# A change to a kernel

A Trainium2 kernel in raw Bass. Each change is traced through the code before it is run; then its result is given, and at the end why.

## The inputs

From the reference program:

~~~python
kernel_name = 'mk_xattn_ffn_d1_seqx_r8_f1d4cc'
~~~

The reference program's inputs, by name, type and shape:

~~~text
x: float32 [16, 64, 512]
ctx_4096: float32 [16, 64, 512]
fside_Bx32xSxS2_0: float32 [16, 32, 64, 64]
mask_BxSxS2_bk0: bool [16, 64, 64]
L0_xattn_Wq: float32 [512, 4096]
L0_xattn_Wk: float32 [512, 4096]
L0_xattn_Wv: float32 [512, 4096]
L0_xattn_Wo: float32 [4096, 512]
L0_ffn_base_W: float32 [512, 512]
L0_ffn_base_b: float32 [512]
L0_ffn_router_W: float32 [15, 512]
L0_ffn_router_b: float32 [15]
L0_ffn_A: float32 [8, 16, 512]
L0_ffn_B: float32 [8, 512, 16]
L0_ffn_expert_map: int32 [15]
~~~

## The kernel

This version passes the check below. Parts that the changes do not touch are left out, as marked.

~~~python
from contextlib import ExitStack
import concourse.bass as bass
from concourse import mybir
F32 = mybir.dt.float32
F32R = mybir.dt.float32r
U32 = mybir.dt.uint32
U8 = mybir.dt.uint8
I32 = mybir.dt.int32
ALU = mybir.AluOpType
ACT = mybir.ActivationFunctionType
AX = mybir.AxisListType
P = 128
B, S, D, H, DH = 16, 64, 512, 32, 128
T = B * S
NT = T // P
DC = D // P
HALF = T // 2
# ... lines 18 to 28 left out
TW = {2: 1, 3: 0, 4: 2, 6: 3}
RAW = {0: (0, 0), 1: (1, 0), 5: (1, 1)}
NV, NK, NQ = 16, 16, 16
NBLK = NV + NK + NQ
NSET = 4 + NK + NQ
QA = NV + NK
def wset(n):
# ... lines 36 to 50 stand in the diff
RB = 11
BASE = 16512
def xattn_ffn(nc, x, ctx_in, bias_in, mask_in, Wq, Wk, Wv, Wo, base_W, base_b, router_W, router_b,
# ... lines 54 to 68 left out
    with ExitStack() as stack:
        def at(name, offset, shape, dt=F32):
            return nc.alloc_sbuf_tensor_at(name, shape, dt, offset=BASE + offset)
        def bank(name):
            return stack.enter_context(nc.psum_tensor(name, [P, 512], F32))
        def sem(name):
            return stack.enter_context(nc.semaphore(name))
        R0 = 0
        co_hi = at("co_hi", R0, [P, 7, 2, HALF], F32R)
        co_lo = at("co_lo", R0 + 28672, [P, 7, 2, HALF], F32R)
# ... lines 79 to 100 left out
        wv_hi = at("wv_hi", R1, [P, 7, 2, HALF], F32R)
        wv_lo = at("wv_lo", R1 + 28672, [P, 7, 2, HALF], F32R)
# ... lines 103 to 114 left out
        ctx = at("ctx", R3, [P, NT, D])
        y = at("y", R3, [P, NT, D])
        R4 = 145408
        wv_raw = at("wv_raw", R4, [P, DC, 2 * HALF])
        madd = at("madd", R4, [P, NB, S])
        bias = [at(f"bias{i}", R4 + 2048 * (1 + i), [P, NB, S]) for i in range(2)]
        sc = at("sc", R4 + 6144, [P, NB, S])
        pr = [at(f"pr{i}", R4 + 8192 + 2048 * i, [P, NB, S]) for i in range(2)]
        pT = at("pT", R4 + 12288, [P, NT, S])
        wk_raw = [at(f"wk_raw{i}", R4 + 16384 + 4096 * i, [P, DC, 2 * DH]) for i in range(2)]
# ... lines 125 to 130 stand in the diff
        twv = at("twv", R5, [P, 4, 2, HALF])
        twk = at("twk", R5, [P, 4, 2, DH])
        xn = at("xn", R5 + 4096, [P, NX, D])
# ... lines 134 to 141 left out
        hwT_lo = at("hwT_lo", R6 + 1024, [P, 2, P], F32R)
        xn2 = at("xn2", R6 + 8192, [P, NX, D])
        R7 = R6 + 16384
# ... lines 145 to 150 stand in the diff
        some = at("some", r7, [P, NB])
        mx = at("mx", r7 + 32, [P, NB])
        sm = at("sm", r7 + 64, [P, NB])
# ... lines 154 to 161 left out
        pP = [bank("pP0"), bank("pP1")]
# ... lines 163 to 175 left out
        def first_turn(j):
            return (pS, pO[0])[j % 2]
        def second_turn(j):
            return (pT_, pO[1])[j % 2]
        ld_ctx = [sem(f"ld_ctx{i}") for i in range(NT)]
        ld_x = [sem(f"ld_x{i}") for i in range(NT)]
        ld_v0 = [[sem(f"ld_v0_{r}{c}") for c in range(2)] for r in range(2)]
        ld_wv = sem("ld_wv")
        ld_wk = [sem("ld_wk0"), sem("ld_wk1")]
        ld_wo, ld_k, ld_v = sem("ld_wo"), sem("ld_k"), sem("ld_v")
        ld_bias = [sem("ld_bias0"), sem("ld_bias1")]
        ld_mask, ld_small, ld_ffn = sem("ld_mask"), sem("ld_small"), sem("ld_ffn")
        put = [[sem(f"put{i}_{n}") for n in range(4)] for i in range(2)]
        stored = sem("stored")
        made0, made, mask_made, msk, sel_made = sem("made0"), sem("made"), sem("mask_made"), sem("msk"), sem("sel_made")
        warmed = sem("warmed")
        ln_step, ve_made, rstd_made, xn_made = sem("ln_step"), sem("ve_made"), sem("rstd_made"), sem("xn_made")
        shift_made, xn2_made = sem("shift_made"), sem("xn2_made")
        turned, turned_hi, turned_lo = sem("turned"), sem("turned_hi"), sem("turned_lo")
# ... lines 195 to 201 stand in the diff
        c1_made, u_made, v_made = sem("c1_made"), sem("u_made"), sem("v_made")
        c11_made, c12_made, c21_made, c22_made = sem("c11_made"), sem("c12_made"), sem("c21_made"), sem("c22_made")
        wo_h, wo_l = sem("wo_h"), sem("wo_l")
        bias_made, s_full, s_read = sem("bias_made"), sem("s_full"), sem("s_read")
        sm_step, sub_made, exp_made, p_made = sem("sm_step"), sem("sub_made"), sem("exp_made"), sem("p_made")
        t_full, t_made = sem("t_full"), sem("t_made")
        o_full, o_hi, o_lo = sem("o_full"), sem("o_hi"), sem("o_lo")
        y_full, y_added = sem("y_full"), sem("y_added")
        fw_full, fw_hi, fw_lo = sem("fw_full"), sem("fw_hi"), sem("fw_lo")
        g_full, r_step, lg_made, ex_made, hw_made = (sem("g_full"), sem("r_step"), sem("lg_made"),
                                                     sem("ex_made"), sem("hw_made"))
        hwT_full, hwT_h, hwT_l = sem("hwT_full"), sem("hwT_h"), sem("hwT_l")
        yb_made, f_full, out_made = sem("yb_made"), sem("f_full"), sem("out_made")
# ... lines 215 to 228 left out
        def raw_block(w, r, c):
            raw, width = raw_of(w)
            return raw[:, 2 * r:2 * r + 2, c * width:(c + 1) * width]
        def tw_of(w):
            return twv if w < 4 else twk
        def w_source(w, slot):
            return tw_of(w)[:, TW[slot], :, :] if slot in TW else raw_block(w, *RAW[slot])
        def w_part(w, part):
            return ((wv_hi, wv_lo) if w < 4 else (wk_hi, wk_lo))[part]
        def a_part(j, part):
            return ((co_hi, co_lo) if j < 4 else (xo_hi, xo_lo))[part]
        def tile_cols(j):
            return slice(j % 4 * P, (j % 4 + 1) * P)
        def piece(n, i):
            if n < QA:
                return stage[n % 2][i][:, :]
            return q[:, i % 2, i // 2 * HALF:(i // 2 + 1) * HALF]
# ... lines 246 to 251 left out
        def wait_raw(eng, w, *blocks):
            if w == 0:
                for r, c in blocks:
                    eng.wait_ge(ld_v0[r][c], 16)
            elif w < 4:
                eng.wait_ge(ld_wv, 16 * w)
            else:
                eng.wait_ge(ld_wk[w % 2], 16 * ((w - 4) // 2 + 1))
# ... lines 260 to 270 left out
        def _(sp):
# ... lines 272 to 274 left out
            def load_ctx(t):
                sp.dma_start(ctx[:, t, :], ctx_d[:, t, :]).then_inc(ld_ctx[t], 16)
# ... lines 277 to 287 left out
            def load_bias(h):
                for f in range(2):
                    for i in range(2):
                        sp.dma_start(bias[h % 2][64 * f:64 * f + 64, i::2, :], bias_d[f, i, h]
                                     ).then_inc(ld_bias[h % 2], 16)
            def load_wo(i):
                sp.dma_start(wo_raw[:, :, :], wo_d[:, 2 * i:2 * i + 2, :]).then_inc(ld_wo, 16)
            def load_k(i):
                sp.dma_start(k[:, :, :], k_hbm[2 * i:2 * i + 2].rearrange("h p t -> p h t")).then_inc(ld_k, 16)
# ... lines 297 to 299 left out
            def store(n, i, made_):
                sp.wait_ge(made_, n + 1)
# ... lines 302 to 305 left out
                sp.dma_start(dst, stage[n % 2][i][:, :]).then_inc(put[n % 2][i], 16)
            load_ctx(0)
            load_wv0(0, 0)
            load_ctx(1)
# ... lines 310 to 317 stand in the diff
            for n in range(QA + 1):
                if n == QA:
                    for i in range(4):
                        sp.wait_ge(put[0][i], 16 * QA // 2)
# ... lines 322 to 328 left out
                if 0 < n:
                    store(n - 1, 2, c21_made)
                if n < QA:
                    store(n, 3, c22_made)
                if n in (0, 4, 8):
# ... lines 334 to 352 stand in the diff
            load_wk(22)
            sp.wait_ge(prod, DONE[QA - 1, 4])
            sp.dma_start(bb[:, :], base_b.partition_broadcast(P)).then_inc(ld_small, 16)
            sp.dma_start(rb[:, :], router_b.partition_broadcast(P)).then_inc(ld_small, 16)
            sp.dma_start(mapi[:, :], emap.partition_broadcast(P)).then_inc(ld_small, 16)
            for i in range(NP):
                if i + 23 < NSET:
                    load_wk(i + 23)
                if i + 1 < NP:
                    sp.wait_ge(s_read, 2 * i + 1)
                    load_bias(2 * i + 2)
                    sp.wait_ge(s_full, 2 * i + 2)
                    load_k(i + 1)
                    sp.wait_ge(s_read, 2 * i + 2)
                    load_bias(2 * i + 3)
                    sp.wait_ge(wo_l, i + 1)
                    load_wo(i + 1)
# ... lines 370 to 376 stand in the diff
                    for o in range(DC):
                        sp.dma_start(b_raw[:, o, :].rearrange("p (e r) -> p e r", e=E), b_d[:, o]
                                     ).then_inc(ld_ffn, 16)
            for t in range(NT):
                sp.wait_ge(out_made, t + 1)
                sp.dma_start(out_d[:, t, :], y[:, t, :]).then_inc(stored, 16)
            sp.wait_ge(stored, 16 * NT)
        @block.gpsimd
        def _(pool):
# ... lines 386 to 395 left out
            def sums_of_b(w):
# ... lines 397 to 402 left out
                nc.gpsimd.tensor_tensor(tw[:, 0, :, :], raw_block(w, 1, 1), raw_block(w, 0, 1), ALU.subtract
                                        ).then_inc(tw_made, 1)
                pool.wait_ge(w_lo[2], w)
                pool.wait_ge(tw_made, 4 * w + 1)
                nc.gpsimd.tensor_tensor(tw[:, 1, :, :], tw[:, 0, :, :], raw_block(w, 0, 0), ALU.add
                                        ).then_inc(tw_made, 1)
                pool.wait_ge(w_lo[4], w)
                nc.gpsimd.tensor_tensor(tw[:, 2, :, :], raw_block(w, 0, 1), raw_block(w, 0, 0), ALU.subtract
                                        ).then_inc(tw_made, 1)
                pool.wait_ge(w_lo[6], w)
                pool.wait_ge(tw_made, 4 * w + 2)
                nc.gpsimd.tensor_tensor(tw[:, 3, :, :], raw_block(w, 1, 0), tw[:, 1, :, :], ALU.subtract
                                        ).then_inc(tw_made, 1)
            def add_mask(h):
# ... lines 417 to 437 stand in the diff
                if n >= NV - 1:
                    sums_of_b(wset(n + 1))
                if 16 <= n < 28 and n % 3 == 1:
# ... lines 441 to 445 left out
            def lower_wo(i):
                pool.wait_ge(wo_h, i + 1)
                hi, lo = wo[i % 2]
# ... lines 449 to 458 left out
            for t in range(NT):
                b = t % NX
                if t >= NX:
                    pool.wait_ge(xn2_made, t - NX + 1)
# ... lines 463 to 466 left out
            for t in range(NT):
                pool.wait_ge(xn2_made, t + 1)
                nc.gpsimd.tensor_tensor(y[:, t, :], y[:, t, :], bb[:, :], ALU.add).then_inc(yb_made, 1)
        @block.scalar
        def _(act):
            act.wait_ge(made0, 2)
# ... lines 473 to 479 stand in the diff
                act.wait_ge(prod, DONE[n, 6])
                if n >= 2:
                    act.wait_ge(c21_made, n - 1)
                nc.scalar.copy(u_s[n % 2][:, :], x_bank(n)[:, :]).then_inc(u_made, 1)
            def copy_v(n):
                act.wait_ge(prod, DONE[n, 5])
                if n >= 1:
                    act.wait_ge(c22_made, n)
                nc.scalar.copy(v_s[:, :], x_bank(n)[:, :]).then_inc(v_made, 1)
            def copy_c12(n):
                act.wait_ge(prod, DONE[n, 3])
                wait_piece(act, n, 1)
                nc.scalar.copy(piece(n, 1), x_bank(n)[:, :]).then_inc(c12_made, 1)
# ... lines 493 to 501 stand in the diff
                nc.scalar.copy(w_part(w, 0)[:, slot, :, :], w_source(w, slot)).then_inc(w_hi[slot], 1)
            def first_high(j):
# ... lines 504 to 540 stand in the diff
                    higher(w, 1)
                    copy_u(n)
                    higher(w, 2)
# ... lines 544 to 550 stand in the diff
                    higher(late, 6)
                    copy_c12(n)
                    higher(w, 5)
                    higher(w, 6)
                    break
                if w is not None:
                    higher(w, 1)
                if late is not None:
# ... lines 559 to 572 stand in the diff
                act.wait_ge(sub_made, h + 1)
                nc.scalar.activation(pr[h % 2][:, :, :], sc[:, :, :], ACT.Exp).then_inc(exp_made, 1)
            def turned_p(h):
                act.wait_ge(t_full, h + 1)
                nc.scalar.copy(pT[:, :, :], pT_[:, :].rearrange("p (j q) -> p j q", q=64)).then_inc(t_made, 1)
            def o_high(h):
                i, s = h // 2, h % 2
                for n in range(2):
                    act.wait_ge(o_full, 2 * h + n + 1)
                    if s == 0 and n == 0 and i >= 2:
                        act.wait_ge(y_full, NT * (i - 1))
                    nc.scalar.copy(of_parity(oT[i % 2][0], s, n), pO[n][:, :].rearrange("p (t q) -> p t q", q=S)
                                   ).then_inc(o_hi, 1)
            def wo_high(i):
                act.wait_ge(ld_wo, 16 * (i + 1))
                if i >= 2:
                    act.wait_ge(y_full, NT * (i - 1))
                nc.scalar.copy(wo[i % 2][0][:, :, :], wo_raw[:, :, :]).then_inc(wo_h, 1)
            def split_ffn(n):
# ... lines 592 to 595 left out
                else:
                    nc.scalar.copy(dst, src).then_inc(fw_hi, 1)
            for i in range(NP - 1):
# ... lines 599 to 604 stand in the diff
                if w is not None:
                    higher(w, 1)
                exp(2 * i + 1)
                turned_p(2 * i)
# ... lines 609 to 636 left out
            for n in range(DC, NFW):
                split_ffn(n)
            for i in range(NT + 1):
                if i < NT:
# ... lines 641 to 652 stand in the diff
                act.wait_ge(lg_made, n + 1)
                tiles = slice(n * NRB, (n + 1) * NRB)
                nc.scalar.activation(ex[:, tiles, :], lg[:, tiles, :], ACT.Exp).then_inc(ex_made, 1)
            for t in range(NT):
                act.wait_ge(hwT_full, t + 1)
                nc.scalar.copy(hwT_hi[:, t % 2, :], pTurn[t % 2][:, 0:P]).then_inc(hwT_h, 1)
        @block.vector
        def _(dve):
            def lower(dst, src, hi, done):
                nc.vector.tensor_tensor(dst, src, hi.bitcast(F32), ALU.subtract).then_inc(done, 1)
            def lower_w(w, slot):
                dve.wait_ge(w_hi[slot], w + 1)
                lower(w_part(w, 1)[:, slot, :, :], w_source(w, slot), w_part(w, 0)[:, slot, :, :], w_lo[slot])
            def make_c11(n):
                dve.wait_ge(prod, DONE[n, 2])
                dve.wait_ge(c1_made, n + 1)
                wait_piece(dve, n, 0)
                nc.vector.tensor_tensor(piece(n, 0), y_bank(n)[:, :], c1_s[:, :], ALU.add).then_inc(c11_made, 1)
            def make_c22(n):
                dve.wait_ge(prod, DONE[n, 7])
                dve.wait_ge(v_made, n + 1)
                wait_piece(dve, n, 3)
                nc.vector.tensor_tensor(piece(n, 3), y_bank(n)[:, :], v_s[:, :], ALU.add).then_inc(c22_made, 1)
            def make_c21(n):
                dve.wait_ge(prod, DONE[n, 4])
                wait_piece(dve, n, 2)
                nc.vector.tensor_tensor(piece(n, 2), y_bank(n)[:, :], u_s[n % 2][:, :], ALU.add).then_inc(c21_made, 1)
            def first_low(j):
                cols = tile_cols(j)
# ... lines 682 to 710 stand in the diff
            def aggregate(n):
                nc.vector.bn_aggr(mv[:, n % NX, :], st[:, n % NX, :]).then_inc(ln_step, 1)
            def plus_eps(n):
                b = n % NX
# ... lines 715 to 731 left out
                    plus_eps(m)
            def normalise(n):
                for m, t in ((2 * n, n), (2 * n + 1, n + 4)):
# ... lines 735 to 762 stand in the diff
                    lower_w(w, 0)
                    make_c11(n)
                    lower_w(w, 1)
                    lower_w(w, 2)
# ... lines 767 to 774 left out
                    lower_w(w, 6)
                    break
                if w is not None:
# ... lines 778 to 787 stand in the diff
                    sums_of_a(j)
                if w is not None:
                    lower_w(w, 2)
# ... lines 791 to 797 stand in the diff
                    dve.wait_ge(ld_mask, 64)
                    nc.vector.tensor_scalar(madd[:, :, :], mask8[:, :, :], -NEG, NEG, ALU.mult, ALU.add
                                            ).then_inc(mask_made, 1)
# ... lines 801 to 805 left out
            def split_ffn(n):
                dve.wait_ge(fw_hi, n + 1)
                dst, src = ffn_weight(n, 1)
                hi, _ = ffn_weight(n, 0)
# ... lines 810 to 821 left out
            def scores(h):
                dve.wait_ge(s_full, h + 1)
                dve.wait_ge(bias_made, h + 1)
                nc.vector.scalar_tensor_tensor(out=sc[:, :, :], in0=pS[:, :].rearrange("p (b k) -> p b k", k=S),
                                               scalar=SCALE, in1=bias[h % 2][:, :, :], op0=ALU.mult,
                                               op1=ALU.add).then_inc(s_read, 1)
                dve.wait_ge(s_read, h + 1)
                nc.vector.tensor_reduce(mx[:, :], sc[:, :, :], AX.X, ALU.max).then_inc(sm_step, 1)
                dve.wait_ge(sm_step, 4 * h + 1)
                nc.vector.tensor_tensor(sc[:, :, :], sc[:, :, :],
                                        mx[:, :].unsqueeze(2).to_broadcast([P, NB, S]),
                                        ALU.subtract).then_inc(sub_made, 1)
# ... lines 834 to 849 left out
            for i in range(NP - 1):
                n = QA + 1 + i
                w = next_set(n)
                h = 2 * i
# ... lines 854 to 863 stand in the diff
                if w is not None:
                    lower_w(w, 1)
# ... lines 866 to 959 left out
            for i in range(NT + 3):
# ... lines 961 to 969 left out
                if i >= 3:
                    t = i - 3
                    dve.wait_ge(turned_hi, t + 1)
                    cols = slice(t * P, (t + 1) * P)
# ... lines 974 to 987 left out
        def _(pe):
            def product(bank_, pairs, first=True, last=True, read_between=False):
                terms = [(a[i], b[j]) for a, b in pairs for i, j in ((0, 0), (1, 0), (0, 1))]
                for n, (a, b) in enumerate(terms):
# ... lines 992 to 1014 stand in the diff
                             for c in range(2)]
                dst = (x_bank if p in (1, 6, 5, 3) else y_bank)(n)
                product(dst[:, :], pairs, first=p in (1, 2, 7), last=p in (2, 3, 4), read_between=True).then_inc(prod, 1)
            def turn(src, dst):
                for c in range(DC):
                    mm = nc.tensor.transpose(dst[:, c * P:(c + 1) * P], src[:, c * P:(c + 1) * P], ident[:, :])
                mm.then_inc(turned, 1)
            def turn_ctx(t, dst):
# ... lines 1023 to 1029 stand in the diff
                else:
                    m = 2 * (j - 4)
                    pe.wait_ge(xn_made, m + 2)
                    turn(xn[:, m % NX, :], first_turn(j))
                    turn(xn[:, (m + 1) % NX, :], second_turn(j))
            def warm_up(count):
# ... lines 1036 to 1054 stand in the diff
            for n in range(2, QA):
                times(n, 1)
                times(n - 1, 3)
                times(n, 2)
# ... lines 1059 to 1064 stand in the diff
            for p in (1, 2, 6, 7, 5):
                times(QA, p)
            times(QA - 1, 3)
# ... lines 1068 to 1071 left out
            def scores(h):
                if h % 2 == 0:
                    pe.wait_ge(ld_k, 16 * (h // 2 + 1))
                    pe.wait_ge(c11_made, QA + h // 2 + 1)
                else:
                    pe.wait_ge(c12_made, QA + h // 2 + 1)
# ... lines 1078 to 1088 left out
            def turn_p(h):
                pe.wait_ge(p_made, h + 1)
                if h >= 1:
                    pe.wait_ge(t_made, h)
                for j in range(NB // 2):
                    mm = nc.tensor.transpose(pT_[:, j * P:(j + 1) * P],
                                             pr[h % 2][:, 2 * j:2 * j + 2, :].rearrange("p a k -> p (a k)"), ident[:, :])
                mm.then_inc(t_full, 1)
            def times_v(h):
                if h % 2 == 0:
                    pe.wait_ge(ld_v, 16 * (h // 2 + 1))
                pe.wait_ge(t_made, h + 1)
                if h >= 1:
                    pe.wait_ge(o_lo, 2 * h)
                s = h % 2
                for t in range(NT):
                    for d in range(2):
                        for i in range(2):
                            rows = slice(64 * i, 64 * i + 64)
                            mm = nc.tensor.matmul(pO[i][64 * d:64 * d + 64, t * S:(t + 1) * S],
                                                  v[rows, t, s * DH + 64 * d:s * DH + 64 * d + 64],
                                                  pT[rows, t, :], start=True, stop=True)
                            if t == NT - 1 and d == 1:
                                mm.then_inc(o_full, 1)
            def times_wo(pair, t, heads=(0, 1)):
# ... lines 1114 to 1122 left out
                cols = slice(t * P, (t + 1) * P)
# ... lines 1124 to 1128 left out
            def ffn_weights(n):
# ... lines 1130 to 1149 left out
                else:
                    for o in range(DC):
                        mm = nc.tensor.transpose(dst[:, o * P:(o + 1) * P], b_raw[:, o, :], ident[:, :])
                mm.then_inc(fw_full, 1)
# ... lines 1154 to 1159 stand in the diff
                scores(h + 1)
                times(n, 2)
                times_wo(i - 1, 1)
# ... lines 1163 to 1203 left out
            def xt_parts(t):
                cols = slice(t * P, (t + 1) * P)
# ... lines 1206 to 1214 left out
            def base(t):
# ... lines 1216 to 1219 left out
                product(pF[t % 4][:, :], [(xt, (fw[0][:, c, :], fw[1][:, c, :])) for c, xt in enumerate(xt_parts(t))],
                        last=False)
# ... lines 1222 to 1226 left out
            def lora(t):
                pe.wait_ge(hwT_l, t + 1)
                product(pF[t % 4][:, :], [((hwT_hi[:, t % 2, :], hwT_lo[:, t % 2, :]), (bt[0][:, :], bt[1][:, :]))],
                        first=False).then_inc(f_full, 1)
# ... lines 1231 to 1277 left out
~~~

## The check

Each version is built for the chip and then run in the instruction-level simulator with its race detector on. The run must end, and the outputs must be finite and agree with the reference within bounds. A version can fail by a data race, a semaphore race, a deadlock, NaN or inf, wrong values, a read of memory that it has not written, or a refusal by the build. The simulator fills memory that was never written with NaN and refuses most reads of bytes that still belong to an earlier tile.

## Change 1, to the kernel above

~~~diff
--- before.py
+++ after.py
@@ -36,15 +36,19 @@
     return n // 4 if n < NV else n - 12
 def last_of(w):
     return 4 * w + 3 if w < 4 else w + 12
-ORDER = [(0, 1), (1, 1), (0, 2), (1, 2), (0, 6), (0, 7), (0, 5), (0, 3), (0, 4), (1, 6), (1, 7), (1, 5)]
-for n_ in range(2, QA):
+ORDER = [(1, 1), (0, 2), (1, 2), (0, 4), (0, 3), (0, 7), (1, 6), (1, 7), (1, 5), (2, 1), (1, 3), (2, 2), (1, 4),
+         (2, 6), (2, 7), (2, 5)]
+for n_ in range(3, QA):
     ORDER += [(n_, 1), (n_ - 1, 3), (n_, 2), (n_ - 1, 4), (n_, 6), (n_, 7), (n_, 5)]
 ORDER += [(QA, p) for p in (1, 2, 6, 7, 5)] + [(QA - 1, 3), (QA - 1, 4), (QA, 3), (QA, 4)]
 for n_ in range(QA + 1, NBLK):
     ORDER += [(n_, p) for p in (1, 2, 6, 7, 5, 3, 4)]
 DONE = {step: i + 1 for i, step in enumerate(ORDER)}
-FIRST_TURN = [0, 1] + list(range(4, 16, 2))
-SECOND_TURN = [2, 3] + list(range(5, 17, 2))
+FIRST_TURN = [0, 1, 4, 6, 10, 12, 14, 16]
+SECOND_TURN = [2, 3, 5, 7, 11, 13, 15, 17]
+AGAIN = (8, 9)
+NTURN = 18
+SUM_ORDER = [1, 2, 3, 0, 4, 5, 6, 7]
 NFW = DC + DC // 2 + 1
 NX = 4
 NRB = NT // 2
@@ -125,6 +129,7 @@
         a_raw = at("a_raw", R4 + 16384, [P, D])
         r_raw = at("r_raw", R4 + 18432, [NR, D])
         b_raw = at("b_raw", R4 + 20480, [P, DC, ER])
+        b12 = [at("b12_hi", R4 + 16384, [P, 2, HALF], F32R), at("b12_lo", R4 + 20480, [P, 2, HALF], F32R)]
         low = [at("low_c", R2, [P, DC, P]), at("low_x", R4 + 6144, [P, DC, P])]
         sums_a = [at("sums_c", R2 + 2048, [P, 4, 2, P]), at("sums_x", R4 + 8192, [P, 4, 2, P])]
         R5 = R4 + 24576
@@ -145,6 +150,7 @@
         c1_s = at("c1_s", R7, [P, HALF])
         u_s = [at("u_s0", R7 + 2048, [P, HALF]), at("u_s1", R7 + 7168 + 416, [P, HALF])]
         v_s = at("v_s", R7 + 4096, [P, HALF])
+        a21 = [at("a21_hi", R7 + 7168 + 416, [P, 2, P], F32R), at("a21_lo", R7 + 7168 + 1440, [P, 2, P], F32R)]
         ident = at("ident", R7 + 6144, [P, P])
         mask8 = at("mask8", R7 + 6656, [P, NB, S], U8)
         r7 = R7 + 7168
@@ -195,7 +201,8 @@
         low_made, sum_step = sem("low_made"), sem("sum_step")
         a01_hi, a01_lo, a6_hi, a6_lo = sem("a01_hi"), sem("a01_lo"), sem("a6_hi"), sem("a6_lo")
         as_hi, as_lo = sem("as_hi"), sem("as_lo")
-        tw_made, t3_half, t1_first = sem("tw_made"), sem("t3_half"), sem("t1_first")
+        tw_made = sem("tw_made")
+        b12_h, b12_l, a21_h, a21_l = sem("b12_h"), sem("b12_l"), sem("a21_h"), sem("a21_l")
         w_hi = [sem(f"w_hi{i}") for i in range(7)]
         w_lo = [sem(f"w_lo{i}") for i in range(7)]
         prod = sem("prod")
@@ -310,8 +317,8 @@
             load_wv0(1, 0)
             load_ctx(4)
             load_wv0(0, 1)
+            load_ctx(5)
             load_wv0(1, 1)
-            load_ctx(5)
             for t in (2, 3):
                 load_ctx(t)
                 load_ctx(t + 4)
@@ -334,19 +341,20 @@
                     load_wv(n // 4 + 1)
                 if n == 6:
                     for t in range(NT):
-                        sp.wait_ge(turned, 8)
+                        sp.wait_ge(turned, 10)
                         sp.dma_start(y[:, t, :], x_d[:, t, :]).then_inc(ld_x[t], 16)
                 if n == 7:
                     for f in range(2):
                         for i in range(2):
                             sp.dma_start(mask8[64 * f:64 * f + 64, i::2, :], mask_d[f, i]).then_inc(ld_mask, 16)
                 if n in (9, 10):
+                    sp.wait_ge(prod, DONE[0, 7])
                     load_wk(n - 5)
-                if n == 30:
+                if n == 20:
+                    load_wo(0)
+                if n in (28, 29):
                     sp.wait_ge(as_lo, 8)
-                    load_bias(0)
-                    load_bias(1)
-                    load_wo(0)
+                    load_bias(n - 28)
             for i in range(4):
                 sp.wait_ge(put[1][i], 16 * QA // 2)
             load_v(0)
@@ -370,7 +378,7 @@
                     sp.wait_ge(o_full, 4 * (i + 1))
                     load_v(i + 1)
                 if i == NP - 2:
-                    sp.wait_ge(prod, 7 * NBLK)
+                    sp.wait_ge(prod, len(ORDER))
                     sp.dma_start(bw_raw[:, :, :], bw_d).then_inc(ld_ffn, 16)
                     sp.dma_start(a_raw[:, :], a_d).then_inc(ld_ffn, 16)
                     sp.dma_start(r_raw[:, :], router_W).then_inc(ld_ffn, 16)
@@ -417,21 +425,6 @@
                 pool.wait_ge(ld_bias[h % 2], 64 * (h // 2 + 1))
                 b = bias[h % 2]
                 nc.gpsimd.tensor_tensor(b[:, :, :], b[:, :, :], madd[:, :, :], ALU.add).then_inc(bias_made, 1)
-            def lower_w(w, slot):
-                pool.wait_ge(w_hi[slot], w + 1)
-                nc.gpsimd.tensor_tensor(w_part(w, 1)[:, slot, :, :], w_source(w, slot),
-                                        w_part(w, 0)[:, slot, :, :].bitcast(F32), ALU.subtract).then_inc(w_lo[slot], 1)
-            wait_raw(pool, 0, (0, 0), (0, 1), (1, 1))
-            nc.gpsimd.tensor_tensor(twv[:, 0, 1, :], wv_raw[:, 3, HALF:], wv_raw[:, 1, HALF:], ALU.subtract
-                                    ).then_inc(t3_half, 1)
-            nc.gpsimd.tensor_tensor(twv[:, 2, :, :], raw_block(0, 0, 1), raw_block(0, 0, 0), ALU.subtract
-                                    ).then_inc(t1_first, 1)
-            lower_w(0, 3)
-            pool.wait_ge(tw_made, 2)
-            wait_raw(pool, 0, (1, 0))
-            nc.gpsimd.tensor_tensor(twv[:, 3, :, :], raw_block(0, 1, 0), twv[:, 1, :, :], ALU.subtract
-                                    ).then_inc(tw_made, 2)
-            lower_w(0, 6)
             for n in range(QA + 1):
                 if n in (1, 5, 9):
                     sums_of_b(n // 4 + 1)
@@ -473,7 +466,7 @@
             nc.scalar.activation(warm[:, :], mhalf[:, :], ACT.Exp).then_inc(warmed, 1)
             def copy_p1(n):
                 act.wait_ge(prod, DONE[n, 1])
-                if n >= 1:
+                if n >= 2:
                     act.wait_ge(c11_made, n)
                 nc.scalar.copy(c1_s[:, :], x_bank(n)[:, :]).then_inc(c1_made, 1)
             def copy_u(n):
@@ -493,9 +486,7 @@
             def higher(w, slot):
                 if w >= 1 and w != 4:
                     act.wait_ge(prod, DONE[last_of(w - 1), PROD[slot]])
-                if w == 0 and slot == 4:
-                    act.wait_ge(t1_first, 1)
-                elif slot in TW:
+                if slot in TW:
                     act.wait_ge(tw_made, 4 * w + 1 + TW[slot])
                 else:
                     wait_raw(act, w, RAW[slot])
@@ -504,37 +495,49 @@
                 act.wait_ge(turned, FIRST_TURN[j] + 1)
                 nc.scalar.copy(a_part(j, 0)[:, 0:2, :, tile_cols(j)],
                                first_turn(j)[:, :].rearrange("p (k c t) -> p k c t", k=2, c=2)).then_inc(a01_hi, 1)
-            def second_rows(j):
+            def rows_out(j):
+                act.wait_ge(turned, AGAIN[1] + 1 if j == 0 else SECOND_TURN[j] + 1)
+                if j != 1:
+                    act.wait_ge(sum_step, 4 * SUM_ORDER.index(j))
+                nc.scalar.copy(low[j // 4][:, :, :], second_turn(j)[:, :].rearrange("p (c t) -> p c t", c=DC)
+                               ).then_inc(low_made, 1)
+            def last_high(j):
                 cols = tile_cols(j)
                 act.wait_ge(turned, SECOND_TURN[j] + 1)
-                if j >= 1:
-                    act.wait_ge(sum_step, 4 * j)
-                nc.scalar.copy(low[j // 4][:, :, :], second_turn(j)[:, :].rearrange("p (c t) -> p c t", c=DC)
-                               ).then_inc(low_made, 1)
                 nc.scalar.copy(a_part(j, 0)[:, 6, :, cols],
                                second_turn(j)[:, 2 * P:4 * P].rearrange("p (c t) -> p c t", c=2)).then_inc(a6_hi, 1)
             def sums_high(j):
-                act.wait_ge(sum_step, 4 * (j + 1))
+                act.wait_ge(sum_step, 4 * (SUM_ORDER.index(j) + 1))
                 nc.scalar.copy(a_part(j, 0)[:, 2:6, :, tile_cols(j)], sums_a[j // 4][:, :, :, :]).then_inc(as_hi, 1)
+            def piece_of_first(i, p, bank_, made_):
+                act.wait_ge(prod, DONE[0, p])
+                nc.scalar.copy(piece(0, i), bank_[:, :]).then_inc(made_, 1)
             first_high(0)
             higher(0, 0)
             first_high(1)
             higher(0, 1)
-            second_rows(0)
-            copy_p1(0)
-            sums_high(0)
+            last_high(0)
+            act.wait_ge(turned, SECOND_TURN[0] + 1)
+            nc.scalar.copy(a21[0][:, :, :], second_turn(0)[:, 0:2 * P].rearrange("p (c t) -> p c t", c=2)
+                           ).then_inc(a21_h, 1)
+            wait_raw(act, 0, (0, 1))
+            nc.scalar.copy(b12[0][:, :, :], raw_block(0, 0, 1)).then_inc(b12_h, 1)
+            rows_out(1)
+            last_high(1)
+            higher(0, 5)
+            piece_of_first(0, 2, pP[0], c11_made)
+            copy_p1(1)
+            sums_high(1)
             higher(0, 3)
             higher(0, 2)
+            piece_of_first(2, 4, pP[1], c21_made)
+            piece_of_first(1, 3, pP[0], c12_made)
+            piece_of_first(3, 7, pP[1], c22_made)
             higher(0, 4)
-            second_rows(1)
-            copy_u(0)
-            higher(0, 5)
-            sums_high(1)
-            copy_v(0)
-            higher(0, 6)
             for n in range(1, QA + 1):
                 w, late, j = next_set(n), late_set(n), prep_at(n)
-                copy_p1(n)
+                if n > 1:
+                    copy_p1(n)
                 if w is not None:
                     higher(w, 0)
                 if n == QA:
@@ -544,7 +547,8 @@
                     higher(w, 3)
                     copy_v(n)
                     higher(w, 4)
-                copy_c12(n - 1)
+                if n > 1:
+                    copy_c12(n - 1)
                 if late is not None:
                     higher(late, 5)
                 if n == QA:
@@ -559,14 +563,21 @@
                     higher(late, 6)
                 if j is not None:
                     first_high(j)
-                    second_rows(j)
+                    rows_out(j)
+                    last_high(j)
                 copy_u(n)
                 if w is not None:
                     higher(w, 2)
                     higher(w, 3)
                 if j is not None:
                     sums_high(j)
+                if n == 1:
+                    higher(0, 6)
+                if n == 2:
+                    rows_out(0)
                 copy_v(n)
+                if n == 2:
+                    sums_high(0)
                 if w is not None:
                     higher(w, 4)
             def exp(h):
@@ -599,6 +610,25 @@
                 n = QA + 1 + i
                 w = next_set(n)
                 copy_p1(n)
+                if i == 0:
+                    higher(w, 0)
+                    exp(0)
+                    higher(w, 1)
+                    copy_u(n)
+                    higher(w, 2)
+                    higher(w, 3)
+                    turned_p(0)
+                    exp(1)
+                    copy_v(n)
+                    higher(w, 4)
+                    o_high(0)
+                    wo_high(0)
+                    turned_p(1)
+                    copy_c12(n)
+                    higher(w, 5)
+                    o_high(1)
+                    higher(w, 6)
+                    continue
                 if w is not None:
                     higher(w, 0)
                 exp(2 * i)
@@ -641,12 +671,12 @@
                     b = i % NX
                     act.wait_ge(shift_made, i + 1)
                     if i >= NX:
-                        act.wait_ge(turned, 2 * NT + i - NX + 1)
+                        act.wait_ge(turned, NTURN + i - NX + 1)
                     nc.scalar.activation(xn2[:, b, :], y[:, i, :], ACT.Identity, scale=rstd[:, b:b + 1],
                                          bias=shift[:, b:b + 1]).then_inc(xn2_made, 1)
                 if i >= 1:
                     t = i - 1
-                    act.wait_ge(turned, 2 * NT + t + 1)
+                    act.wait_ge(turned, NTURN + t + 1)
                     nc.scalar.copy(xT_hi[:, :, t * P:(t + 1) * P],
                                    pTurn[t % 2][:, :].rearrange("p (c t) -> p c t", c=DC)).then_inc(turned_hi, 1)
             for n in range(NT // NRB):
@@ -682,29 +712,33 @@
                 dve.wait_ge(a01_hi, j + 1)
                 lower(a_part(j, 1)[:, 0:2, :, cols], first_turn(j)[:, :].rearrange("p (k c t) -> p k c t", k=2, c=2),
                       a_part(j, 0)[:, 0:2, :, cols], a01_lo)
+            def last_low(j):
+                cols = tile_cols(j)
+                dve.wait_ge(a6_hi, j + 1)
+                lower(a_part(j, 1)[:, 6, :, cols], second_turn(j)[:, 2 * P:4 * P].rearrange("p (c t) -> p c t", c=2),
+                      a_part(j, 0)[:, 6, :, cols], a6_lo)
             def sums_of_a(j):
-                cols, low_, s = tile_cols(j), low[j // 4], sums_a[j // 4]
+                low_, s, k = low[j // 4], sums_a[j // 4], SUM_ORDER.index(j)
                 one = first_turn(j)[:, :].rearrange("p (k c t) -> p k c t", k=2, c=2)
-                two_ = second_turn(j)[:, 2 * P:4 * P].rearrange("p (c t) -> p c t", c=2)
-                dve.wait_ge(low_made, j + 1)
-                if j >= 1:
-                    dve.wait_ge(as_lo, j)
+                dve.wait_ge(low_made, k + 1)
+                if k >= 1:
+                    dve.wait_ge(as_lo, k)
                 nc.vector.tensor_tensor(s[:, 2, :, :], low_[:, 0:2, :], low_[:, 2:4, :], ALU.add).then_inc(sum_step, 1)
                 if j >= 2:
                     first_low(j)
-                dve.wait_ge(sum_step, 4 * j + 1)
+                dve.wait_ge(sum_step, 4 * k + 1)
                 nc.vector.tensor_tensor(s[:, 0, :, :], s[:, 2, :, :], one[:, 0, :, :], ALU.subtract
                                         ).then_inc(sum_step, 1)
                 nc.vector.tensor_tensor(s[:, 1, :, :], one[:, 0, :, :], low_[:, 0:2, :], ALU.subtract
                                         ).then_inc(sum_step, 1)
-                dve.wait_ge(sum_step, 4 * j + 2)
+                dve.wait_ge(sum_step, 4 * k + 2)
                 nc.vector.tensor_tensor(s[:, 3, :, :], one[:, 1, :, :], s[:, 0, :, :], ALU.subtract
                                         ).then_inc(sum_step, 1)
-                dve.wait_ge(a6_hi, j + 1)
-                lower(a_part(j, 1)[:, 6, :, cols], two_, a_part(j, 0)[:, 6, :, cols], a6_lo)
+                if j >= 1:
+                    last_low(j)
             def sums_low(j):
                 cols = tile_cols(j)
-                dve.wait_ge(as_hi, j + 1)
+                dve.wait_ge(as_hi, SUM_ORDER.index(j) + 1)
                 lower(a_part(j, 1)[:, 2:6, :, cols], sums_a[j // 4][:, :, :, :], a_part(j, 0)[:, 2:6, :, cols], as_lo)
             def sums(n, t):
                 nc.vector.bn_stats(st[:, n % NX, :], y[:, t, :]).then_inc(ln_step, 1)
@@ -735,28 +769,46 @@
                     b = m % NX
                     dve.wait_ge(rstd_made, m + 1)
                     if m >= NX:
-                        dve.wait_ge(turned, 8 + m - NX + 1)
+                        dve.wait_ge(turned, 10 + m - NX + 1)
                     nc.vector.tensor_scalar(xn[:, b, :], y[:, t, :], mv[:, b, 0:1], rstd[:, b:b + 1],
                                             ALU.subtract, ALU.mult).then_inc(xn_made, 1)
+            def first_t3():
+                for rc in ((0, 1), (1, 1)):
+                    dve.wait_ge(ld_v0[rc[0]][rc[1]], 16)
+                nc.vector.tensor_tensor(twv[:, 0, :, :], raw_block(0, 1, 1), raw_block(0, 0, 1), ALU.subtract
+                                        ).then_inc(tw_made, 1)
+            def first_t2():
+                dve.wait_ge(tw_made, 1)
+                nc.vector.tensor_tensor(twv[:, 1, :, :], twv[:, 0, :, :], raw_block(0, 0, 0), ALU.add
+                                        ).then_inc(tw_made, 1)
+            def first_t1():
+                nc.vector.tensor_tensor(twv[:, 2, :, :], raw_block(0, 0, 1), raw_block(0, 0, 0), ALU.subtract
+                                        ).then_inc(tw_made, 1)
+            def first_t4():
+                dve.wait_ge(tw_made, 2)
+                nc.vector.tensor_tensor(twv[:, 3, :, :], raw_block(0, 1, 0), twv[:, 1, :, :], ALU.subtract
+                                        ).then_inc(tw_made, 1)
             lower_w(0, 0)
             first_low(0)
             first_low(1)
             lower_w(0, 1)
-            sums_of_a(0)
-            for rc in ((0, 0), (0, 1), (1, 1)):
-                dve.wait_ge(ld_v0[rc[0]][rc[1]], 16)
-            nc.vector.tensor_tensor(twv[:, 0, 0, :], wv_raw[:, 2, HALF:], wv_raw[:, 0, HALF:], ALU.subtract
-                                    ).then_inc(t3_half, 1)
-            dve.wait_ge(t3_half, 2)
-            nc.vector.tensor_tensor(twv[:, 1, :, :], twv[:, 0, :, :], raw_block(0, 0, 0), ALU.add).then_inc(tw_made, 2)
-            sums_low(0)
+            dve.wait_ge(a21_h, 1)
+            last_low(0)
+            lower(a21[1][:, :, :], second_turn(0)[:, 0:2 * P].rearrange("p (c t) -> p c t", c=2), a21[0][:, :, :],
+                  a21_l)
+            dve.wait_ge(b12_h, 1)
+            lower(b12[1][:, :, :], raw_block(0, 0, 1), b12[0][:, :, :], b12_l)
+            lower_w(0, 5)
+            first_t3()
+            first_t2()
+            sums_of_a(1)
+            sums_low(1)
             lower_w(0, 2)
-            make_c11(0)
+            make_c11(1)
+            lower_w(0, 3)
+            first_t1()
             lower_w(0, 4)
-            lower_w(0, 5)
-            sums_of_a(1)
-            make_c22(0)
-            sums_low(1)
+            first_t4()
             for n in range(1, QA + 1):
                 w, late, j = next_set(n), late_set(n), prep_at(n)
                 if n == QA:
@@ -778,10 +830,12 @@
                     lower_w(w, 0)
                 if late is not None:
                     lower_w(late, 5)
-                make_c11(n)
+                if n > 1:
+                    make_c11(n)
                 if w is not None:
                     lower_w(w, 1)
-                make_c21(n - 1)
+                if n > 1:
+                    make_c21(n - 1)
                 if late is not None:
                     lower_w(late, 6)
                 if j is not None:
@@ -791,7 +845,13 @@
                     lower_w(w, 3)
                 if j is not None:
                     sums_low(j)
+                if n == 1:
+                    lower_w(0, 6)
+                if n == 2:
+                    sums_of_a(0)
                 make_c22(n)
+                if n == 2:
+                    sums_low(0)
                 if w is not None:
                     lower_w(w, 4)
                 if n == 15:
@@ -854,10 +914,13 @@
                 scores(h)
                 if w is not None:
                     lower_w(w, 0)
+                if i == 0:
+                    make_c11(n)
                 weights(h)
                 add_tile(i - 1, 0)
                 scores(h + 1)
-                make_c11(n)
+                if i > 0:
+                    make_c11(n)
                 add_tile(i - 1, 1)
                 weights(h + 1)
                 add_tile(i - 1, 2)
@@ -992,23 +1055,30 @@
                     mm = nc.tensor.matmul(bank_, a, b, start=first and n == 0, stop=last and n == len(terms) - 1,
                                           skip_group_check=read_between)
                 return mm
+            def of_slots(j, slot, w):
+                cols, hi, lo = tile_cols(j), w_part(w, 0), w_part(w, 1)
+                return [((co_hi[:, slot, c, cols], co_lo[:, slot, c, cols]), (hi[:, slot, c, :], lo[:, slot, c, :]))
+                        for c in range(2)]
             def times(n, p):
                 w, slot = wset(n), SLOT[p]
                 pe.wait_ge(w_lo[slot], w + 1)
-                if n < 4 or n == QA:
-                    j = n if n < 4 else 7
-                    pe.wait_ge(a01_lo if slot < 2 else (a6_lo if slot == 6 else as_lo), j + 1)
+                if n <= 4 or n == QA:
+                    j = 7 if n == QA else n % 4
+                    if 2 <= slot <= 5:
+                        pe.wait_ge(as_lo, SUM_ORDER.index(j) + 1)
+                    else:
+                        pe.wait_ge(a6_lo if slot == 6 else a01_lo, j + 1)
                 if p in (1, 2):
                     before = n - 1 if n > QA else n - 2
-                    if before >= 0:
+                    if n == 2:
+                        pe.wait_ge(c12_made if p == 1 else c22_made, 1)
+                    elif before >= 0:
                         pe.wait_ge(c12_made if p == 1 else c21_made, before + 1)
                 else:
                     pe.wait_ge({6: c1_made, 7: c11_made, 5: u_made, 3: v_made, 4: c22_made}[p], n + 1)
                 hi, lo = w_part(w, 0), w_part(w, 1)
                 if n < NV:
-                    cols = tile_cols(n)
-                    pairs = [((co_hi[:, slot, c, cols], co_lo[:, slot, c, cols]), (hi[:, slot, c, :], lo[:, slot, c, :]))
-                             for c in range(2)]
+                    pairs = of_slots(n, slot, w)
                 else:
                     ah, al = (co_hi, co_lo) if n < QA else (xo_hi, xo_lo)
                     pairs = [((hi[:, slot, c, :], lo[:, slot, c, :]), (ah[:, slot, c, :], al[:, slot, c, :]))
@@ -1023,7 +1093,13 @@
                 pe.wait_ge(ld_ctx[t], 16)
                 turn(ctx[:, t, :], dst)
             def turn_pair(j):
-                pe.wait_ge(a6_lo, j - 1)
+                if j == 2:
+                    pe.wait_ge(a6_lo, 1)
+                    pe.wait_ge(a21_l, 1)
+                elif j == 4:
+                    pe.wait_ge(as_lo, 4)
+                else:
+                    pe.wait_ge(a6_lo, j - 1)
                 if j < 4:
                     turn_ctx(j, first_turn(j))
                     turn_ctx(j + 4, second_turn(j))
@@ -1036,19 +1112,43 @@
                 for _ in range(count):
                     nc.tensor.transpose(pY[1][:, 0:P], ident[:, :], ident[:, :])
             pe.wait_ge(made, 1)
+            cols0 = tile_cols(0)
+            a21_b12 = [((a21[0][:, c, :], a21[1][:, c, :]), (b12[0][:, c, :], b12[1][:, c, :])) for c in range(2)]
+            a11_b12 = [((co_hi[:, 0, c, cols0], co_lo[:, 0, c, cols0]), (b12[0][:, c, :], b12[1][:, c, :]))
+                       for c in range(2)]
+            a21_b11 = [((a21[0][:, c, :], a21[1][:, c, :]), (wv_hi[:, 0, c, :], wv_lo[:, 0, c, :])) for c in range(2)]
+            a22_b21 = [((co_hi[:, 6, c, cols0], co_lo[:, 6, c, cols0]), (wv_hi[:, 1, c, :], wv_lo[:, 1, c, :]))
+                       for c in range(2)]
+            a12_b22 = [((co_hi[:, 1, c, cols0], co_lo[:, 1, c, cols0]), (wv_hi[:, 5, c, :], wv_lo[:, 5, c, :]))
+                       for c in range(2)]
+            a22_b22 = [((co_hi[:, 6, c, cols0], co_lo[:, 6, c, cols0]), (wv_hi[:, 5, c, :], wv_lo[:, 5, c, :]))
+                       for c in range(2)]
             warm_up(8)
             turn_ctx(0, first_turn(0))
             warm_up(4)
             turn_ctx(1, first_turn(1))
             warm_up(8)
-            times(0, 1)
+            pe.wait_ge(w_lo[0], 1)
+            pe.wait_ge(a01_lo, 1)
+            product(pP[0][:, :], of_slots(0, 0, 0), last=False)
             times(1, 1)
             turn_ctx(4, second_turn(0))
-            times(0, 2)
+            pe.wait_ge(w_lo[1], 1)
+            product(pP[0][:, :], of_slots(0, 1, 0), first=False).then_inc(prod, 1)
             times(1, 2)
             turn_ctx(5, second_turn(1))
-            for p in (6, 7, 5, 3, 4):
-                times(0, p)
+            pe.wait_ge(a21_l, 1)
+            product(pP[1][:, :], a21_b11, last=False)
+            pe.wait_ge(a6_lo, 1)
+            product(pP[1][:, :], a22_b21, first=False).then_inc(prod, 1)
+            pe.wait_ge(c11_made, 1)
+            pe.wait_ge(b12_l, 1)
+            product(pP[0][:, :], a11_b12, last=False)
+            pe.wait_ge(w_lo[5], 1)
+            product(pP[0][:, :], a12_b22, first=False).then_inc(prod, 1)
+            pe.wait_ge(c21_made, 1)
+            product(pP[1][:, :], a21_b12, last=False)
+            product(pP[1][:, :], a22_b22, first=False).then_inc(prod, 1)
             turn_pair(2)
             for p in (6, 7, 5):
                 times(1, p)
@@ -1059,6 +1159,10 @@
                 times(n - 1, 4)
                 if prep_at(n) is not None:
                     turn_pair(prep_at(n))
+                if n == 2:
+                    pe.wait_ge(a6_lo, 3)
+                    turn(ctx[:, 0, :], first_turn(0))
+                    turn(ctx[:, 4, :], second_turn(0))
                 times(n, 6)
                 times(n, 7)
                 times(n, 5)
@@ -1154,6 +1258,21 @@
             for i in range(NP - 1):
                 n = QA + 1 + i
                 h = 2 * i
+                if i == 0:
+                    scores(0)
+                    times(n, 1)
+                    times(n, 2)
+                    scores(1)
+                    times(n, 6)
+                    times(n, 7)
+                    turn_p(0)
+                    times(n, 5)
+                    times_v(0)
+                    turn_p(1)
+                    times(n, 3)
+                    times_v(1)
+                    times(n, 4)
+                    continue
                 scores(h)
                 times(n, 1)
                 times_wo(i - 1, 0)
~~~

### Trace

1. Hunks in order.
- ORDER, FIRST_TURN, SECOND_TURN, AGAIN, NTURN and SUM_ORDER are rewritten, so `prod` and `turned` are renumbered.
- New buffers: `b12` at R4+16384 and R4+20480, and `a21` over `u_s1`.
- `t3_half` and `t1_first` are replaced by `b12_h`, `b12_l`, `a21_h`, `a21_l`.
- SP: the ctx(5) load moves; x loads wait `turned` 10; `load_wk` waits DONE[0,7]; `load_wo(0)` moves to n=20 and the bias loads to n=28, 29; the FFN wait becomes len(ORDER).
- Pool: the set-0 block is removed.
- ACT: `copy_p1`'s guard becomes n >= 2, `higher` loses the `t1_first` case, and `second_rows` is split. The prologue drops `copy_p1(0)`, `copy_u(0)`, `copy_v(0)` and adds `piece_of_first`. The n=1, n=2 and i==0 paths change.
- DVE: `last_low` is split off, sums are indexed by SUM_ORDER, `first_t1` to `first_t4` are added, the prologue ends with `make_c11(1)` in place of the n=0 pieces, and the first trips change.
- PE: `times` waits change, n=0 becomes eight direct block products, ctx 0 and 4 are turned again at n=2, and i==0 is reordered.

2. Does ORDER match PE's increments? Prologue: `times(1, 1)` gives 1, the second half of C11 gives 2, `times(1, 2)` 3, C21 4, C12 5, C22 6, then `times(1, 6/7/5)` 7, 8, 9. Trip n=2: (2,1) 10, (1,3) 11, (2,2) 12, (1,4) 13, then 6, 7, 5 give 14, 15, 16. ORDER lists exactly these sixteen. From n=3 the generated seven per trip match the loop.

3. Do the turn numbers match? ctx 0, 1, 4, 5 are turns 0 to 3, pair 2 is 4 and 5, pair 3 is 6 and 7, the repeats are 8 and 9, and pair 4 is 10 and 11. FIRST_TURN and SECOND_TURN agree. The xn reuse wait, `10 + m - NX + 1`, names the turn that read xn m-4. The 18 turns give NTURN = 18.

4. Is the direct product right? `second_turn(0)[:, 0:2P]` is A21 and slot 6 is A22; RAW gives B11, B21, B22 in slots 0, 1, 5, and `b12` holds raw_block(0,0,1). The pairs are A11·B11+A12·B21, A21·B11+A22·B21, A11·B12+A12·B22 and A21·B12+A22·B22, which are the four pieces. C12 reuses pP[0] after `pe.wait_ge(c11_made, 1)`, and C22 reuses pP[1] after `pe.wait_ge(c21_made, 1)`. The definitions of `x_bank` and `y_bank` are left out, so their bank sharing is not judged.

5. Are the aliased bytes ordered? `b12_hi` takes 2·512·4 = 4096 bytes on `wk_raw0`, and `b12_lo` the same on `wk_raw1`. `load_wk(4)` and `load_wk(5)` wait `prod` at DONE[0,7] = 6, the last product that reads b12. Each `a21` half takes 1024 bytes over the 2048-byte `u_s1`. `copy_u(1)` waits DONE[1,6] = 7, later than C22. Both aliases close on those waits.

6. Are the turn banks free? `turn_pair(2)` rewrites pS and pT_ after `a6_lo` 1 and `a21_l` 1. DVE starts on pT_ only after `dve.wait_ge(a21_h, 1)`, so ACT's two reads there are over and no PSUM collision follows. The repeat turns wait `a6_lo` 3, the end of `sums_of_a(2)`. `turn_pair(4)` waits `as_lo` 4, after `sums_of_a(0)`.

7. Do the sum counts fit? ACT runs `rows_out` in the order 1, 2, 3, 0, so `rows_out(0)` waits `sum_step` 12 and makes `low_made` 4. DVE's `sums_of_a(0)` waits `low_made` 4 and `as_lo` 3. `sums_high(0)` waits `sum_step` 16. All agree.

8. Which waits counted on the removed n=0 copies? The deleted `copy_p1(0)` had made `c1_made` 1. `copy_u(0)` and `copy_v(0)` did the same for `u_made` and `v_made`. `piece_of_first` increments only the four piece semaphores: `c11_made`, `c21_made`, `c12_made`, `c22_made`. Does any added line give the missing increments? None in the diff does. The increments are only in `copy_p1`, `copy_u` and `copy_v`, and the first calls are now for n=1.

9. The values by hand. ACT's `copy_p1(1)` waits `prod` >= 1, skips the `n >= 2` guard and makes `c1_made` 1. DVE's prologue then reaches `make_c11(1)`. It waits `prod` 3, which is reachable, and then `dve.wait_ge(c1_made, n + 1)`, meaning `c1_made` >= 2. That line is unchanged.

10. Who can make the second increment? The next call is ACT's `copy_p1(2)`; the n=1 trip skips it under `if n > 1:`. It first needs DONE[2,1] = 10, and it needs `act.wait_ge(c11_made, n)`, which is 2. One `c11_made` comes from `piece_of_first(0, ...)` and the second is `make_c11(1)` itself. The cycle is `make_c11(1)` → `c1_made` 2 → `copy_p1(2)` → `c11_made` 2 → `make_c11(1)`.

11. Can another engine break it? PE passes C22 and `turn_pair(2)`, then stops in `times(1, 6)` on `c1_made` >= 2, from `{6: c1_made, ...}[p], n + 1`. `prod` stays at 6. ACT does `sums_high(1)` and its prologue copies, then stops in `higher(0, 4)`: it waits `tw_made` 3, which needs `first_t1`, behind `make_c11(1)` on DVE. The Trainium skill, in its PSUM page, calls the ScalarE and VectorE queues strict FIFO, so nothing later on those queues passes the blocked wait. Three engines are stuck.

12. Is it confined to `c1_made`? No. `times(1, 5)` waits `u_made` 2 while `copy_u(1)` makes it 1, and `times(1, 3)` waits `v_made` 2 while `copy_v(1)` makes it 1. Each is a further blocked wait of the same kind.

13. Could another fault be met sooner? Pool's `sums_of_b(1)` also increments `tw_made` and could mix with DVE's `first_t1`, but the set-1 raw data must arrive first and the waits of `load_wv` are left out. The moved `load_wo(0)` depends on `wo_raw`'s place, also left out, and comes at n=20, which is never reached. The i==0 order is not reached either.

14. Weighing: numbering, aliases and bank handoffs of the new prologue hold as printed. The off-by-one count on `c1_made` is certain on every schedule and sits in the first microseconds of work. The forecast is a hang with DVE in `make_c11(1)`, PE in `times(1, 6)` and ACT in `higher(0, 4)`.

Verdict before the run: it deadlocks (chance of passing: 3 in 100).

### Result

The version deadlocked.

~~~text
DeadlockException: Deadlock detected!
simulate(): machine quiescent with 24 timeline(s) still parked — deadlock:
  core 0 I-1437: parked on SemWait { wait: SyncWait { sync_type: semaphore, id: 163, ant_name: Some("tw_made"), wait_mode: sem_ge_imm, wait_value: Some(3), wait_reg: None }, receive_overhead_ns: 8 }
  core 0 I-169: parked on SemWait { wait: SyncWait { sync_type: semaphore, id: 163, ant_name: Some("tw_made"), wait_mode: sem_ge_imm, wait_value: Some(4), wait_reg: None }, receive_overhead_ns: 0 }
  core 0 I-3209: parked on SemWait { wait: SyncWait { sync_type: semaphore, id: 183, ant_name: Some("c1_made"), wait_mode: sem_ge_imm, wait_value: Some(2), wait_reg: None }, receive_overhead_ns: 7 }
  core 0 I-5581: parked on SemWait { wait: SyncWait { sync_type: semaphore, id: 183, ant_name: Some("c1_made"), wait_mode: sem_ge_imm, wait_value: Some(2), wait_reg: None }, receive_overhead_ns: 29 }
[cut]
~~~

## Trying a fix

Steps 8 to 12 found it. `c1_made` parked at 2 matches `make_c11(1)` and `times(1, 6)`; `tw_made` at 3 matches `higher(0, 4)`. The `tw_made` 4 wait is likely in a left-out load guard. Each first remaining copy must also supply block 0's count.

~~~diff
--- before.py
+++ after.py
@@ -469,15 +469,15 @@
                 if n >= 2:
                     act.wait_ge(c11_made, n)
-                nc.scalar.copy(c1_s[:, :], x_bank(n)[:, :]).then_inc(c1_made, 1)
+                nc.scalar.copy(c1_s[:, :], x_bank(n)[:, :]).then_inc(c1_made, 2 if n == 1 else 1)
             def copy_u(n):
                 act.wait_ge(prod, DONE[n, 6])
                 if n >= 2:
                     act.wait_ge(c21_made, n - 1)
-                nc.scalar.copy(u_s[n % 2][:, :], x_bank(n)[:, :]).then_inc(u_made, 1)
+                nc.scalar.copy(u_s[n % 2][:, :], x_bank(n)[:, :]).then_inc(u_made, 2 if n == 1 else 1)
             def copy_v(n):
                 act.wait_ge(prod, DONE[n, 5])
                 if n >= 1:
                     act.wait_ge(c22_made, n)
-                nc.scalar.copy(v_s[:, :], x_bank(n)[:, :]).then_inc(v_made, 1)
+                nc.scalar.copy(v_s[:, :], x_bank(n)[:, :]).then_inc(v_made, 2 if n == 1 else 1)
             def copy_c12(n):
                 act.wait_ge(prod, DONE[n, 3])
~~~

After `copy_p1(1)`, `copy_u(1)` and `copy_v(1)` the counts are 2, and after block n they are n + 1, as every printed wait expects, and any left-out wait on the old numbering still fits. `make_c11(1)` then frees `first_t1` and `times(1, 6)`. Unreached code remains the risk: the mixing of `tw_made` between DVE and Pool, the place of `wo_raw` at n=20, and the reordered first attention trip. The printed waits there show no cycle. Chance of passing: 73 in 100.

The patched version passed the check.

The pass confirms that the first remaining copies can carry the missing counts; it was not run on a chip. The patch cures the fault and gives up no overlap or part of the change. The cause's "must also supply" is too strong: the printed waits on `c1_made`, `u_made` and `v_made` in `make_c11`, `make_c22` and `times` could instead drop to `n`, while the waits of `times` on `c11_made` and `c22_made` stay at `n + 1`; left-out waits on the three semaphores would have to be checked. It is also not `make_c11(1)` that frees `times(1, 6)`: both wait for `c1_made` 2, and the patched `copy_p1(1)` frees both. No run tested the `u_made` and `v_made` edits alone. The "left-out load guard" was a guess.

## Why change 1 failed

The rule comes from the code: a wait for a count needs increments that add up to it and can be reached without passing the wait itself. Before the change `copy_p1(0)`, `copy_u(0)` and `copy_v(0)` supplied one each, so copy n brought its semaphore to n + 1. Adding 2 at n=1 restores that numbering, and each consumer still waits for its own copy. A chip would hang too, since the semaphore never reaches its value (not run).

The trace in hindsight. The forecast was right, by the real cause. Steps 8 to 10 decided it, and step 12's `u_made` and `v_made` counts were real too; the patched version mends all three. Step 13 rested on left-out lines for `sums_of_b` and `wo_raw`; the pass settles both doubts for the check only. Who issued the message's wait on `tw_made` 4 cannot be told from the printed lines. Step 4 left the bank sharing of `x_bank` and `y_bank` open. Step 1 is wrong that the prologue of DVE ends with `make_c11(1)`: `lower_w(0, 3)`, `first_t1()`, `lower_w(0, 4)` and `first_t4()` follow it, and step 11 rightly counts `first_t1` as behind it.

To carry over. When a first iteration is replaced by special code, list every semaphore its removed calls incremented, and recount every wait on them from the first remaining trip, whatever the form of its count.
